# A change to a kernel

A Trainium2 kernel in raw Bass. Each change is traced through the code before it is run; then its result is given, and at the end why.

## The inputs

The reference program's inputs, by name, type and shape:

~~~text
x: float32 [6250, 32]
src: int32 [106250]
dst: int32 [106250]
edge_attr_3: float32 [106250, 3]
L0_gnn_g: float32 [32, 192]
L0_gnn_mu: float32 [6, 3]
L0_gnn_sigma: float32 [6, 3]
L0_gnn_root: float32 [32, 32]
L0_gnn_bias: float32 [32]
L1_gnn_W1_l: float32 [32, 64]
L1_gnn_b1: float32 [64]
L1_gnn_W1_r: float32 [32, 64]
L1_gnn_W2_l: float32 [64, 32]
L1_gnn_b2: float32 [32]
L1_gnn_W2_r: float32 [64, 32]
L2_gnn_stn1_w: float32 [125, 1, 64]
L2_gnn_stn1_b: float32 [64]
L2_gnn_stn2_w: float32 [125, 64, 64]
L2_gnn_stn2_b: float32 [64]
L2_gnn_stn3_w: float32 [64, 64]
L2_gnn_stn3_b: float32 [64]
L2_gnn_stn4_w: float32 [64, 3]
L2_gnn_stn4_b: float32 [3]
L2_gnn_conv_w: float32 [125, 32, 32]
L2_gnn_conv_b: float32 [32]
L3_gnn_W_l_in: float32 [64, 32]
L3_gnn_b_l_in: float32 [64]
L3_gnn_W_r_in: float32 [64, 32]
L3_gnn_W_l_out: float32 [32, 64]
L3_gnn_b_l_out: float32 [32]
L3_gnn_W_r_out: float32 [32, 64]
~~~

## The kernel

This version passes the check below. Parts that the changes do not touch are left out, as marked.

~~~python
from contextlib import ExitStack
import numpy as np
import concourse.bass as bass
from concourse import mybir
F32 = mybir.dt.float32
I32 = mybir.dt.int32
I16 = mybir.dt.int16
BF16 = mybir.dt.bfloat16
F16 = mybir.dt.float16
ALU = mybir.AluOpType
ACT = mybir.ActivationFunctionType
AX = mybir.AxisListType
ENG = mybir.EngineType
ds = bass.ds
P = 128
N = 6250
E = 106250
C = 32
NB = -(-N // P)
NP = NB * P
EP, EJ = P, 832
# ... lines 22 to 28 left out
G = 4
R = 4
STEP = G * R
TILES_N = -(-((E + NB * (P - 1)) // P) // STEP) * STEP
# ... lines 33 to 35 left out
RUN = 8
PAYW = RUN // 2 + 1
QUADS = P // RUN
TILES_D = -(-((E + (RUN - 1) * NB * NB + NB * (P - RUN)) // P + 1) // STEP) * STEP
UBD = 6
NTD = -(-((E + (RUN - 1) * NB * NB + NB * (P - RUN)) // P + 1) // (UBD * G))
assert NTD * UBD * G <= TILES_D
DSETS = TILES_D * QUADS // P
SSETS = -(-(((E + (RUN - 1) * NB * NB) // RUN + NB * (P - 1)) // P + 1) // 16) * 16
RUNW = 112
assert NT * TURN == TILES_N and NT % 2 == 0
CELLS = 64
TILES_C = -(-((E + CELLS * (P - 1)) // P) // STEP) * STEP
TD = TILES_D + STEP
TC = TILES_C + G
AW = C + 1
PER_BANK = 512 // AW
ABANKS = -(-NB // PER_BANK)
PER_BANK2 = 512 // (2 * AW)
ABANKS2 = -(-NB // PER_BANK2)
MQ = 8
MAPLEN = MQ * P
assert max(TILES_C, TILES_N, TILES_D, SSETS) <= MAPLEN
KS, KD = 5, 3
KW = KS ** KD
KG = 6
XW = KG * C
FAR = float(1 << 20)
RLOC, RSRC, RDLOC, RATT, RFRAC, RROWR, RROWC, RBLK, RW = 0, 1, 2, 3, 6, 9, 10, 11, 12
MSRC, MLOC, MATT, MGAU, MFRAC, MROWR, MROWC, META = 0, 1, 2, 5, 11, 14, 15, 16
DREC = XW + META
SRC, LOC, ATT, NEWP, FRAC, ROWR, ROWC, DW = 0, 1, 2, 5, 8, 11, 12, 13
# ... lines 68 to 71 left out
def build(nc, A, out, debug=None):
    ctx = ExitStack()
    with ctx:
        uniq = [0]
        def sb_in(c, name, shape, dt=F32):
            uniq[0] += 1
            return c.enter_context(nc.sbuf_tensor(f"{name}_{uniq[0]}", shape, dt))
        phase_sems = []
        def sem_in(c, name):
            uniq[0] += 1
            phase_sems.append(nc.alloc_semaphore(f"{name}_{uniq[0]}"))
            return phase_sems[-1]
# ... lines 84 to 87 left out
        def dram(name, shape, dt=F32):
            return nc.dram_tensor(name, shape, dt).ap()
# ... lines 90 to 96 stand in the diff
        src_d = dram("src_d", (P * TILES_D,))
        run_ids = dram("run_ids", (P * SSETS, PAYW))
        loc_s = dram("loc_s", (SSETS * RUN * P,), BF16)
        F1, F2 = 64, 32
        cell1 = dram("cell1", (P * TC, F1 + 4))
# ... lines 102 to 104 left out
        iota_f = sb_in(ctx, "iota_f", [P, P])
        ident = sb_in(ctx, "ident", [P, P])
        ident_b = sb_in(ctx, "ident_b", [P, P], BF16)
        before = sb_in(ctx, "before", [P, P])
        ones = sb_in(ctx, "ones", [P, P])
        lane_c = sb_in(ctx, "lane_c", [P, 1])
# ... lines 111 to 114 left out
        maps = {k: sb_in(ctx, f"maps_{k}", [1, tiles], I32) for k, tiles in (
# ... lines 116 to 119 left out
        tick = nc.alloc_semaphore("tick")
        def bcast(ap, shape):
            return ap.to_broadcast(shape)
        def sort_bases(then, c, totals):
            tot_i, nt, st, endt = c["tot_i"], c["nt"], c["st"], c["endt"]
            bins = totals.shape[-1]
            then(nc.vector.tensor_scalar(tot_i[:, :], totals, float(P - 1), None, ALU.add))
            then(nc.vector.tensor_scalar(tot_i[:, :], tot_i[:, :], 7, None, ALU.arith_shift_right))
            then(nc.vector.tensor_copy(nt[:, :], tot_i[:, :]))
# ... lines 129 to 134 stand in the diff
            then(nc.vector.tensor_tensor(cmp[:, :, B], bcast(endt[:, B].unsqueeze(1), [P, MQ, bins]),
                                         bcast(tau[:, :].unsqueeze(2), [P, MQ, bins]), ALU.is_le))
            then(nc.vector.tensor_reduce(tb[:, :], cmp[:, :, B], AX.X, ALU.add))
            then(nc.vector.tensor_scalar(tb[:, :], tb[:, :], float(bins - 1), None, ALU.min))
            if tag[0] == "c":
                then(nc.vector.tensor_copy(tbi[:, :], tb[:, :]))
                then(nc.vector.tensor_scalar(c["d0"][:, :], tbi[:, :], 4, None, ALU.arith_shift_right))
                then(nc.vector.tensor_scalar(c["d1"][:, :], tbi[:, :], 2, None, ALU.arith_shift_right))
# ... lines 143 to 160 stand in the diff
        def count_bins(v, c, key, bins):
            marks = c["marks"]
            for b in range(bins):
                if b >= 2:
                    v.wait_ge(c["counted"], b - 1)
                nc.vector.tensor_scalar(marks[b % 2][:, :], key, iota_f[:, b:b + 1], None, ALU.is_equal).then_inc(c["marked"], 1)
            nc.vector.memset(c["rank"][:, :], NOWHERE).then_inc(c["kept"], 1)
# ... lines 168 to 178 left out
        def keep_ranks(v, then, c, key, bins, tiles, row_out):
            marks, rank, pos, lane, half = c["marks"], c["rank"], c["pos"], c["lane"], c["rank"].shape[1] // 2
            def keep(b):
                v.wait_ge(c["ranked"], b + 1)
                v.wait_ge(c["kept"], b + 1)
# ... lines 184 to 226 left out
        def rank_pe(pe, c, bins):
            marks, half = c["marks"], c["rank"].shape[1] // 2
            pe.wait_ge(c["carried"], 1)
            for b in range(bins):
                pe.wait_ge(c["marked"], bins + b + 1)
                if b >= 2:
                    pe.wait_ge(c["kept"], b)
                for h in range(2):
                    at = ps[:, 4 + 2 * (b % 2) + h, 0:half]
# ... lines 236 to 239 left out
        def sort_pe(pe, c, bins):
            count_pe(pe, c, bins)
            pe.wait_ge(c["spread"], 1)
# ... lines 243 to 256 stand in the diff
            s["marks"] = [sb_in(c, f"mark{n}", [P, cols], BF16) for n in range(2)]
            s["parts"] = sb_in(c, "parts", [P, cols], F16)
# ... lines 259 to 270 left out
        def sort_consts(then, s):
# ... lines 272 to 276 left out
            then(nc.vector.tensor_tensor(s["twice"][:, :], ident[:, 0:CELLS], ident[:, CELLS:P], ALU.add))
            then(nc.vector.scalar_tensor_tensor(out=place[:, :], in0=ident[:, 0:CELLS], scalar=float(P), in1=ident[:, CELLS:P],
# ... lines 279 to 285 stand in the diff
        def cells_dve(then, pseudo, i0, frac, key):
            then(nc.vector.tensor_scalar(frac, pseudo, float(KS - 1), None, ALU.mult))
            then(nc.vector.tensor_scalar(i0, frac, 1.0, None, ALU.is_ge))
            then(nc.vector.scalar_tensor_tensor(out=i0, in0=frac, scalar=2.0, in1=i0, op0=ALU.is_ge, op1=ALU.add))
            then(nc.vector.scalar_tensor_tensor(out=i0, in0=frac, scalar=3.0, in1=i0, op0=ALU.is_ge, op1=ALU.add))
# ... lines 291 to 296 left out
        def chain(v, sem):
            at = [0]
            def then(ins):
                at[0] += 1
                ins.then_inc(sem, 1)
                v.wait_ge(sem, at[0])
# ... lines 303 to 332 left out
        def blank_tables(eng, sem, tables):
            parts, filled = 8, 0
            for table, pad, tiles in tables:
                groups = tiles // 2
                view = table.rearrange("(p t u) w -> p t (u w)", p=P, u=2)
# ... lines 338 to 351 left out
        with ExitStack() as c:
            src_i = sb_in(c, "src_i", [EP, EJ], I32)
            dst_i = sb_in(c, "dst_i", [EP, EJ], I32)
            att = sb_in(c, "att", [EP, EJ, 3])
            key = sb_in(c, "key", [EP, EJ])
# ... lines 357 to 409 left out
                def _(pool):
                    nc.gpsimd.iota(iota_i[:, :], [[1, P]], 0, 0).then_inc(s_io, 1)
                    nc.gpsimd.iota(lane_i[:, :], [[0, 1]], 0, 1).then_inc(s_io, 1)
                    nc.gpsimd.iota(tau_i[:, :], [[1, MQ]], 0, MQ).then_inc(s_io, 1)
                @block.tensor
                def _(pe):
                    sort_pe(pe, srt["r"], 50)
                    sort_pe(pe, srt["c1"], CELLS)
# ... lines 418 to 484 left out
                def _(act):
                    scatter_feed(act, rings, rec_n[:, :, RROWR], rec_n[:, :, :], 0, True)
                    act.wait_ge(s_var, 1)
                    nc.scalar.activation(std[:, :], var[:, :], ACT.Sqrt).then_inc(s_std, 1)
                    with act.Fori(1, NTURN) as i:
                        scatter_feed(act, rings, rec_n[:, :, RROWR], rec_n[:, :, :], i, False)
                @block.gpsimd
                def _(pool):
                    scatter_pool(pool, rings, rec_r, P * TILES_N)
# ... lines 494 to 560 left out
        NI, NID = TILES_N // STEP, TILES_D // STEP
# ... lines 562 to 568 left out
        def one_hot(oh, rec, t, word):
            return hot_of(oh, rec[:, ds(t, G), word])
        def block_ids(eng, key, t, top, count=G):
            _, ids = nc.values_load_multi_w_load_instructions(
                maps[key][0:1, ds(t, count)], engines=[eng], min_val=0, max_val=top,
                skip_runtime_bounds_check_because="the map's entries are bounded where it is made")
            return ids
        def place_by_runs(row_d):
            COLS = TILES_N
# ... lines 578 to 596 left out
                    def _(sp):
                        sp.dma_start(rec_s[:, :, :].rearrange("p t w -> p (t w)"), rec_r.rearrange("(p t) w -> p (t w)", p=P)).then_inc(s_ld, 16)
                        sp.dma_start(tb_i[:, :], map_dram["r"].rearrange("(p q) -> p q", q=MQ)).then_inc(s_ld, 16)
                        sp.dma_start(map_i[:, :], bcast(map_dram["r"].unsqueeze(0), [CELLS, MAPLEN])).then_inc(s_ld, 16)
                        sort_sp(sp, w, "d", "d")
                        sort_sp(sp, w2, "s", "s")
                        sp.wait_ge(s_ld, 48)
# ... lines 604 to 684 left out
        def split_planes(then, to, rows, rest, t=None):
# ... lines 686 to 700 left out
        def layer_norm(hT, kept=None, planes=None):
# ... lines 702 to 758 left out
                    def _(sp):
                        sp.wait_ge(s_h, 1)
# ... lines 761 to 777 left out
        def send_runs(planes):
            W = RUNW
            RING = 4
            UNROLL = 16
            HU = UNROLL // 2
# ... lines 783 to 787 left out
            with ExitStack() as c:
                loc, hot = sb_in(c, "loc", [P, 2, HU, RUN * P], BF16), sb_in(c, "hot", [P, RING, RUN * P], BF16)
# ... lines 790 to 792 left out
                s_hot, s_pick, s_fill, s_idx = (sem_in(c, n) for n in ("hot", "picked", "filled", "indexed"))
                with nc.Block() as block:
# ... lines 795 to 829 left out
                    def _(act):
                        def body(i, first):
                            for m in range(UNROLL):
                                k, u = i * UNROLL + m, m // HU
                                if m % HU == 0:
                                    if not first:
                                        act.wait_ge(sent[u], 16 * HU * i)
                                    nc.scalar.copy(idx[:, u, :], to_run[:, ds(i * UNROLL + m, HU)]).then_inc(s_idx, 1)
                                act.wait_ge(s_pick, k + 1 + RING)
                                nc.scalar.copy(rec[:, m, :].bitcast(BF16).rearrange("p (h w) -> p h w", h=2),
                                               ps[:, 2 * (m % RING):2 * (m % RING) + 2, 0:HR * W]).then_inc(s_fill, 1)
                        turns(act, TURNS, body)
                    @block.gpsimd
                    def _(pool):
                        last_row = nc.gpsimd.to_reg(DSETS * P - 1)
                        with pool.Fori(0, TURNS) as i:
                            for m in range(UNROLL):
                                u = m // HU
                                if m % HU == 0:
                                    pool.wait_ge(s_idx, 2 * i + u + 1)
                                    nc.gpsimd.sem_inc(tick, 1)
                                if m % 2 == 0:
                                    pool.wait_ge(s_fill, i * UNROLL + m + 2 + RING)
                                    nc.gpsimd.sem_inc(tick, 1)
# ... lines 854 to 856 left out
                                    bounds_check=last_row, oob_is_err=False).then_inc(sent[u], 16)
                        for u in range(2):
# ... lines 859 to 993 stand in the diff
                for b in range(DSETS):
# ... lines 995 to 999 left out
        def source_runs(pay, idx):
# ... lines 1001 to 1004 left out
            with ExitStack() as c:
# ... lines 1006 to 1008 left out
                loc, none = sb_in(c, "loc", [P, DSETS, RUN]), sb_in(c, "none", [P, DSETS, RUN])
                number, number_f = sb_in(c, "number", [P, DSETS], I32), sb_in(c, "number_f", [P, DSETS])
                map_i, of_tile = (h1[0:CELLS, MAPLEN * n:MAPLEN * n + TILES_D] for n in (1, 2))
                map_i = map_i.bitcast(I32)
                sel, shift = sb_in(c, "sel", [P, CH, CELLS]), sb_in(c, "shift", [P, DSETS])
                quads = sb_in(c, "quads", [CELLS, 2, CH * RUN, QUADS])
                locs, loc_tile = sb_in(c, "locs", [P, TILES_D]), sb_in(c, "loc_tile", [P, 8, P], BF16)
# ... lines 1016 to 1027 stand in the diff
                        sp.dma_start(runs[:, :, :], src_d.rearrange("(b p i) -> p b i", p=P, i=RUN)).then_inc(s_io, 16)
                        sp.wait_ge(s_empty, 2)
                        sp.dma_start(run_ids.rearrange("(p b) w -> p (b w)", p=P), empty[:, :, :].rearrange("p b w -> p (b w)")).then_inc(s_far, 16)
                        sp.wait_ge(s_loc_kept, 1)
                        sp.dma_start(loc_d.rearrange("(q p l) -> p q l", q=8, l=P), loc_tile[0:QT, :, :]).then_inc(s_locs_out, 16)
                        sp.wait_ge(s_io, 32)
# ... lines 1034 to 1039 stand in the diff
                    @block.tensor
                    def _(pe):
# ... lines 1042 to 1045 left out
                        pe.wait_ge(s_locs, 1)
                        for q in range(8):
                            tr = nc.tensor.transpose(ps[0:QT, 6 + q // 4, (q % 4) * P:(q % 4 + 1) * P], locs[:, q * QT:(q + 1) * QT], ident[:, :])
                        tr.then_inc(s_loc_turned, 1)
                        pe.wait_ge(s_kept, 1)
# ... lines 1051 to 1060 left out
                    def _(act):
                        act.wait_ge(s_tile, 1)
                        for ch, (b0, nb) in enumerate(chunks):
                            if ch >= 2:
                                act.wait_ge(s_shift, ch - 1)
                            nc.scalar.copy(quads[:, ch % 2, 0:nb * RUN, :],
                                           bcast(of_tile[:, b0 * RUN:(b0 + nb) * RUN].unsqueeze(2), [CELLS, nb * RUN, QUADS])).then_inc(s_quads, 1)
# ... lines 1068 to 1118 left out
                    def _(sp):
                        sp.dma_start(back[:, :, :], run_ids.rearrange("(b p) w -> p b w", p=P)).then_inc(s_io, 16)
                        sp.wait_ge(s_kept, 1)
                        sp.dma_start(loc_s.rearrange("(q r p) -> r q p", r=P, p=P), by_set[:, :, :]).then_inc(s_io, 16)
                        sp.wait_ge(s_io, 32)
# ... lines 1124 to 1134 left out
                    def _(pe):
                        pe.wait_ge(s_loc, 1)
                        for q in range(FULL_Q):
                            tr = nc.tensor.transpose(turned[:, q * P:(q + 1) * P], loc[:, q * P:(q + 1) * P], ident_b[:, :])
                        tr.then_inc(s_turned, 1)
# ... lines 1140 to 1143 left out
        def product(bank, rows, terms, sem=None):
# ... lines 1145 to 1153 left out
        def turn(bank, y, rows, sem):
            for j in range(7):
                tr = nc.tensor.transpose(ps[:, bank, j * rows:(j + 1) * rows], y[0:rows, j * P:(j + 1) * P], ident[0:rows, 0:rows])
            tr.then_inc(sem, 1)
# ... lines 1158 to 1164 left out
        def post_hidden(acc, h_nm, mean, wl, wr, b_in, vl, vr, b_out, planes, t_nm=None):
# ... lines 1166 to 1254 left out
        def post_rows(acc, mean, bias=None):
# ... lines 1256 to 1260 left out
                    def _(sp):
                        if bias is not None:
                            sp.dma_start(b_row[:, :], bcast(bias.unsqueeze(0), [P, C])).then_inc(s_b, 16)
                            sp.wait_ge(s_b, 16)
# ... lines 1265 to 1320 left out
                def then(ins):
                    at[0] += 1
                    ins.then_inc(k, 1)
                    v.wait_ge(k, 4 * ch + at[0])
# ... lines 1325 to 1342 left out
                    def _(sp):
                        sp.wait_ge(s_z, 2)
                        for to, what in ((bt[:, :], column(b1)), (w3[:, :], w_in), (b3[:, :], column(b_in)), (w4[:, 0:KD], w_out),
                                         (b4[:, 0:KD], bcast(b_out.unsqueeze(0), [P, KD]))):
                            sp.dma_start(to, what).then_inc(s_w, 16)
                        sp.wait_ge(s_w, 80)
# ... lines 1349 to 1369 left out
                    def _(act):
                        for e in range(2 * NCH):
                            act.wait_ge(s_low, e + 1)
                            nc.scalar.activation(low[:, :], low[:, :], ACT.Exp).then_inc(s_exp, 1)
# ... lines 1374 to 1838 left out
                s_hot = sem_in(c, "hot")
# ... lines 1840 to 1846 left out
                def through_zeros(first):
                    for q in range(ABANKS2):
                        mm = nc.tensor.matmul(ps[:, q, :], zero[:, 0:P], zero[:, :], start=first, stop=not first)
                    return mm
                with nc.Block() as block:
                    @block.sync
                    def _(sp):
                        with sp.Fori(0, TURNS) as i:
                            for m in range(UNROLL):
                                k, n = i * UNROLL + m, m % RING
                                sp.wait_ge(s_sum, k + 1)
                                sp.dma_start(got[:, n, :, :].rearrange("p g w -> p (g w)"), view[:, ds(k * G * W, G * W)]).then_inc(s_got[n], 16)
                    @block.scalar
                    def _(act):
                        with act.Fori(0, TURNS) as i:
                            for m in range(UNROLL):
                                k, n = i * UNROLL + m, m % RING
                                act.wait_ge(s_got[n], 16 * (2 * i + m // RING + 1))
                                nc.scalar.copy(part[:, n, :, 0, :], got[:, n, :, :]).then_inc(s_msg, 1)
# ... lines 1866 to 1908 left out
        def sum_messages(msgs, F, acc, beside):
            W = F + 1
            PITCH = 2 * AW
            RING = 10
            UNROLL = 2 * RING
# ... lines 1914 to 1925 left out
                def through_zeros(first):
                    for q in range(ABANKS2):
                        mm = nc.tensor.matmul(ps[:, q, :], zero[:, 0:P], zero[:, :], start=first, stop=not first)
                    return mm
                with nc.Block() as block:
                    @block.sync
                    def _(sp):
                        with sp.Fori(0, TURNS) as i:
                            for m in range(UNROLL):
                                k, n = i * UNROLL + m, m % RING
                                sp.wait_ge(s_sum, k + 1)
                                sp.dma_start(got[:, n, :, :].rearrange("p g w -> p (g w)"), view[:, ds(k * G * W, G * W)]).then_inc(s_got[n], 16)
                    @block.scalar
                    def _(act):
                        beside["act"](act)
                    @block.gpsimd
                    def _(pool):
                        beside["pool"](pool)
# ... lines 1944 to 1982 left out
            s["hot"], s["turned"], s["copied"], s["picked"] = (sem_in(c, n) for n in ("hot", "turned", "copied", "picked"))
# ... lines 1984 to 1991 left out
                    tr = nc.tensor.transpose(ps[:, m % 2, g * P:(g + 1) * P], s["oh"][:, m, g, :], ident[:, :])
# ... lines 1993 to 1995 left out
            nc.tensor.sem_inc(s["picked"], R)
# ... lines 1997 to 2025 left out
                    def _(sp):
                        load_weights(sp, s_w)
                        blank_tables(sp, s_blank, blank)
                    @block.vector
                    def _(v):
                        pick_hot(v, s, 0, 0, 0)
                        with v.Fori(0, NID) as i:
                            for n in range(R):
                                pick_hot(v, s, i * R + n + 1, i * STEP + (n + 1) * G, (n + 1) % R)
                    @block.tensor
                    def _(pe):
                        nc.tensor.sem_inc(filled, R)
                        pick_pe(pe, s, nodes, F, pitch, filled)
# ... lines 2039 to 2217 left out
        def place_cells(blank):
            T = slice(0, TILES_D)
            with ExitStack() as c:
                w = sort_own(c, sort_shared(c, TILES_D))
                i0, key, key_b = sb_in(c, "i0", [P, TILES_D, KD]), sb_in(c, "key", [P, TILES_D]), sb_in(c, "key_b", [P, TILES_D], BF16)
                k, s_blank = sem_in(c, "chain"), sem_in(c, "blanked")
                with nc.Block() as block:
                    @block.sync
                    def _(sp):
                        sort_sp(sp, w, "c2", "c")
                    @block.scalar
                    def _(act):
                        blank_tables(act, s_blank, blank)
                    @block.tensor
                    def _(pe):
                        sort_pe(pe, w, CELLS)
                    @block.vector
                    def _(v):
                        then = chain(v, k)
                        sort_consts(then, w)
                        new = rd[:, T, NEWP:NEWP + KD]
# ... lines 2239 to 2249 left out
        with ExitStack() as d:
            acc = sb_in(d, "acc", [KW + 1, NP])
            source_order_pass(acc, A["L2_gnn_stn1_w"].rearrange("k a o -> (k a) o"), A["L2_gnn_stn1_b"], h1[:, :], row_d)
# ... lines 2253 to 2258 stand in the diff
                for c2 in range(2):
                    sp.dma_start(w_sb[c2 * F1:(c2 + 1) * F1, 0:(KW - 1) * F1].rearrange("i (k o) -> i k o", o=F1),
                                 A["L2_gnn_stn2_w"][c2:c2 + KW - 1].rearrange("k i o -> i k o")).then_inc(sem, 16)
            acc = sb_in(d, "acc", [P, NB, AW])
# ... lines 2263 to 2266 left out
        with ExitStack() as c:
            acc_nm, t_nm = sb_in(c, "acc_nm", [P, NB, AW]), sb_in(c, "t_nm", [P, NB * 4])
            h_nm = sb_in(c, "h_rows", [P, NB, C + 1])
            planes = sb_in(c, "planes", [P, NB, RUNW], BF16)
            layer_norm(None, h_nm, planes)
            next_phase()
            with ExitStack() as d:
# ... lines 2274 to 2277 left out
                sums = sb_in(d, "sums", [P, NB, F1 + 1])
# ... lines 2279 to 2294 left out
        with ExitStack() as c:
# ... lines 2296 to 2311 left out
            with ExitStack() as d:
                acc = sb_in(d, "acc", [P, NB, AW])
# ... lines 2314 to 2316 left out
        with ExitStack() as c:
            acc_nm, h_nm = sb_in(c, "acc_nm", [P, NB, AW]), sb_in(c, "h_rows", [P, NB, C + 1])
            planes = sb_in(c, "planes", [P, NB, RUNW], BF16)
# ... lines 2320 to 2331 left out
            s_out = sem_in(c, "stored")
            with nc.Block() as block:
                @block.sync
                def _(sp):
                    full = N // P
                    sp.dma_start(out[0:full * P, :].rearrange("(b p) f -> p b f", p=P), x_nm[:, 0:full, :]).then_inc(s_out, 16)
                    sp.dma_start(out[full * P:N, :], x_nm[0:N - full * P, full, :]).then_inc(s_out, 16)
                    sp.wait_ge(s_out, 32)
# ... lines 2340 to 2360 left out
~~~

## The check

Each version is built for the chip and then run in the instruction-level simulator with its race detector on. The run must end, and the outputs must be finite and agree with the reference within bounds. A version can fail by a data race, a semaphore race, a deadlock, NaN or inf, wrong values, a read of memory that it has not written, or a refusal by the build. The simulator fills memory that was never written with NaN and refuses most reads of bytes that still belong to an earlier tile.

## Change 1, to the kernel above

~~~diff
--- before.py
+++ after.py
@@ -90,7 +90,7 @@
         ps = ctx.enter_context(nc.psum_tensor("ps", [P, 8, 512], F32))
         rec_d = dram("rec_d", (P * TILES_D, DREC))
         rec_r = dram("rec_r", (P * TILES_N, RW))
-        map_dram = {k: dram(f"map_{k}", (MAPLEN,), I32) for k in ("d", "da", "r", "ra", "s", "c1", "c2")}
+        map_dram = {k: dram(f"map_{k}", (MAPLEN,), I32) for k in ("d", "da", "db", "r", "ra", "s", "c1", "c2")}
         QW = C + 1 + 4
         run_rows = dram("run_rows", (P * TILES_D, RUNW // 2))
         loc_d = dram("loc_d", (P * TILES_D,), BF16)
@@ -129,6 +129,17 @@
             then(nc.vector.tensor_tensor_scan(out=endt[:, :], data0=ones[:, 0:bins], data1=nt[:, :], initial=0.0,
                                               op0=ALU.mult, op1=ALU.add))
             then(nc.vector.tensor_tensor(st[:, :], endt[:, :], nt[:, :], ALU.subtract))
+        def psum_address(then, c, tb, to, sets):
+            up = c["up"]
+            per, banks = (PER_BANK2, ABANKS2) if sets == 2 else (PER_BANK, ABANKS)
+            then(nc.vector.tensor_scalar(up[:, :], tb[:, :], float(per), None, ALU.is_ge))
+            for q in range(2, banks):
+                then(nc.vector.scalar_tensor_tensor(out=up[:, :], in0=tb[:, :], scalar=float(q * per), in1=up[:, :],
+                                                    op0=ALU.is_ge, op1=ALU.add))
+            then(nc.vector.tensor_scalar(up[:, :], up[:, :], float(512 - per * sets * AW), None, ALU.mult))
+            then(nc.vector.scalar_tensor_tensor(out=up[:, :], in0=tb[:, :], scalar=float(sets * AW), in1=up[:, :],
+                                                op0=ALU.mult, op1=ALU.add))
+            then(nc.vector.tensor_copy(to[:, :], up[:, :]))
         def sort_map(then, c, tag, bins):
             B, endt = slice(0, bins), c["endt"]
             cmp, tb, tbi = c["cmp"], c["tb"], c["tbi"]
@@ -143,18 +154,11 @@
                 then(nc.vector.scalar_tensor_tensor(out=tb[:, :], in0=c["d0"][:, :], scalar=5.0, in1=tb[:, :],
                                                     op0=ALU.mult, op1=ALU.add))
                 then(nc.vector.tensor_tensor(tb[:, :], tb[:, :], c["d1"][:, :], ALU.add))
-            elif tag != "s":
-                tba, up = c["tba"], c["up"]
-                sets = 2 if tag == "r" else 1
-                per, banks = (PER_BANK2, ABANKS2) if sets == 2 else (PER_BANK, ABANKS)
-                then(nc.vector.tensor_scalar(up[:, :], tb[:, :], float(per), None, ALU.is_ge))
-                for q in range(2, banks):
-                    then(nc.vector.scalar_tensor_tensor(out=up[:, :], in0=tb[:, :], scalar=float(q * per), in1=up[:, :],
-                                                        op0=ALU.is_ge, op1=ALU.add))
-                then(nc.vector.tensor_scalar(up[:, :], up[:, :], float(512 - per * sets * AW), None, ALU.mult))
-                then(nc.vector.scalar_tensor_tensor(out=up[:, :], in0=tb[:, :], scalar=float(sets * AW), in1=up[:, :],
-                                                    op0=ALU.mult, op1=ALU.add))
-                then(nc.vector.tensor_copy(tba[:, :], up[:, :]))
+            elif tag == "r":
+                psum_address(then, c, tb, c["tba"], 2)
+            elif tag == "d":
+                psum_address(then, c, tb, c["tba"], 1)
+                psum_address(then, c, tb, c["tbb"], 2)
             nc.vector.tensor_copy(tbi[:, :], tb[:, :]).then_inc(c["mapped"], 1)
         def halves_of(t):
             return t.rearrange("p (h j) -> p h j", h=2)
@@ -243,14 +247,15 @@
             nc.tensor.matmul(ps[:, 2, 0:CELLS], ones[0:CELLS, :], c["diag"][:, :], start=True, stop=True).then_inc(c["summed"], 1)
             rank_pe(pe, c, bins)
         def sort_sp(sp, c, tag, key):
-            made = [(tag, key, c["tbi"])] + ([(tag + "a", key + "a", c["tba"])] if tag in ("r", "d") else [])
+            made = [(tag, c["tbi"])] + ([(tag + "a", c["tba"])] if tag in ("r", "d") else []) + ([("db", c["tbb"])] if tag == "d" else [])
+            kept = [(tag, key)] + ([(tag + "a", key + "a")] if tag in ("r", "d") else [])
             sp.wait_ge(c["mapped"], 1)
-            for t, _, m in made:
+            for t, m in made:
                 sp.dma_start(map_dram[t].rearrange("(p q) -> p q", q=MQ), m[:, :]).then_inc(c["stored"], 16)
             sp.wait_ge(c["stored"], 16 * len(made))
-            for t, to, _ in made:
+            for t, to in kept:
                 sp.dma_start(maps[to][:, :], map_dram[t][0:maps[to].shape[1]].rearrange("(a q) -> a q", a=1)).then_inc(c["stored"], 16)
-            sp.wait_ge(c["stored"], 32 * len(made))
+            sp.wait_ge(c["stored"], 16 * (len(made) + len(kept)))
         def sort_shared(c, cols):
             s = {k: sb_in(c, k, [P, cols]) for k in ("rank", "total", "seen")}
             s["pos"], s["lane"] = sb_in(c, "pos", [P, cols], I32), sb_in(c, "lane", [P, cols], I32)
@@ -279,7 +284,7 @@
                                                 op0=ALU.mult, op1=ALU.add))
         def sort_own(c, shared):
             s = dict(shared)
-            s["tbi"], s["tba"] = sb_in(c, "tbi", [P, MQ], I32), sb_in(c, "tba", [P, MQ], I32)
+            s["tbi"], s["tba"], s["tbb"] = (sb_in(c, k, [P, MQ], I32) for k in ("tbi", "tba", "tbb"))
             s.update({k: sem_in(c, k) for k in ("marked", "counted", "kept", "spread", "summed", "carried", "ranked",
                                                 "mapped", "stored")})
             return s
@@ -859,135 +864,165 @@
                             pool.wait_ge(sent[u], 16 * HU * TURNS)
         def sum_runs(acc, planes=None):
             W = RUNW
+            GS = 8
+            RING = 6
+            TURNS = TILES_D // (GS * RING)
+            HALF_TURN = RING // 2
+            K = TURNS * RING
+            PAIR = 2 * AW
+            assert TURNS * RING * GS == TILES_D
             view = run_rows.rearrange("(t p) w -> p t w", p=P)
-            sums = ps[:, 0:ABANKS, :].rearrange("p b n -> p (b n)")
+            sums = ps[:, 0:ABANKS2, :].rearrange("p b n -> p (b n)")
             with ExitStack() as c:
-                got, oh = sb_in(c, "got", [P, R, G, W // 2]), sb_in(c, "oh", [P, R, G, P], BF16)
+                got, oh = sb_in(c, "got", [P, RING, GS, W // 2]), sb_in(c, "oh", [P, RING, GS, P], BF16)
                 zero = sb_in(c, "zero", [P, 512], BF16)
-                part = [got[:, n, :, :].bitcast(BF16) for n in range(R)]
-                s_got = [sem_in(c, f"got{n}") for n in range(R)]
+                part = [got[:, n, :, :].bitcast(BF16) for n in range(RING)]
+                s_got = [sem_in(c, f"got{n}") for n in range(RING)]
                 s_hot, s_sum, s_closed, s_zero, s_kept = (sem_in(c, n) for n in ("hot", "summed", "closed", "zeroed", "kept"))
                 if planes is not None:
-                    table = sb_in(c, "table", [P, ABANKS * 512], BF16)
+                    table = sb_in(c, "table", [P, ABANKS2 * 512], BF16)
                     s_table = sem_in(c, "table")
-                    loc, node_hot = sb_in(c, "loc", [P, R, G * P], BF16), sb_in(c, "node_hot", [P, R, G * P], BF16)
-                    both = sb_in(c, "both", [P, R, G, 2, KD])
-                    s_loc = [sem_in(c, f"loc{n}") for n in range(R)]
-                    s_node, s_pick, s_here, s_there, s_new = (sem_in(c, n) for n in ("node_hot", "picked", "here", "there", "new"))
+                    loc, node_hot = sb_in(c, "loc", [P, RING, GS * P], BF16), sb_in(c, "node_hot", [P, RING, GS * P], BF16)
+                    here, there = (sb_in(c, n, [P, RING, GS, KD]) for n in ("here", "there"))
+                    s_loc = [sem_in(c, f"loc{n}") for n in range(RING)]
+                    s_node, s_pick, s_here, s_part, s_there, s_with, s_new = (sem_in(c, n) for n in (
+                        "node_hot", "picked", "here", "there_part", "there", "with_here", "new"))
                 def through_zeros(first):
-                    for q in range(ABANKS):
+                    for q in range(ABANKS2):
                         mm = nc.tensor.matmul(ps[:, q, :], zero[:, 0:P], zero[:, :], start=first, stop=not first)
                     return mm
                 with nc.Block() as block:
                     @block.sync
                     def _(sp):
-                        with sp.Fori(0, NID) as i:
-                            for n in range(R):
-                                k, t = i * R + n, i * STEP + n * G
+                        with sp.Fori(0, TURNS) as i:
+                            for n in range(RING):
+                                k = i * RING + n
                                 if planes is not None:
-                                    sp.wait_ge(s_node, k + 1)
-                                    sp.dma_start(loc[:, n, :], bcast(loc_d[ds(t * P, G * P)].unsqueeze(0), [P, G * P])).then_inc(s_loc[n], 16)
                                     sp.wait_ge(s_there, k + 1)
                                 sp.wait_ge(s_sum, k + 1)
-                                sp.dma_start(got[:, n, :, :], view[:, ds(t, G), :]).then_inc(s_got[n], 16)
+                                sp.dma_start(got[:, n, :, :], view[:, ds(k * GS, GS), :]).then_inc(s_got[n], 16)
                     @block.scalar
                     def _(act):
                         if planes is None:
                             return
-                        for q in range(ABANKS):
-                            b0, nb = q * PER_BANK, min(PER_BANK, NB - q * PER_BANK)
-                            nc.scalar.copy(table[:, q * 512:q * 512 + nb * AW].rearrange("p (b w) -> p b w", w=AW)[:, :, 0:12],
+                        for q in range(ABANKS2):
+                            b0, nb = q * PER_BANK2, min(PER_BANK2, NB - q * PER_BANK2)
+                            nc.scalar.copy(table[:, q * 512:q * 512 + nb * PAIR].rearrange("p (b w) -> p b w", w=PAIR)[:, :, 0:12],
                                            planes[:, b0:b0 + nb, 3 * AW:3 * AW + 12]).then_inc(s_table, 1)
+                        with act.Fori(0, TURNS) as i:
+                            for n in range(RING):
+                                k = i * RING + n
+                                act.wait_ge(s_pick, k + 1)
+                                nc.scalar.dma_start(loc[:, n, :], bcast(loc_d[ds(k * GS * P, GS * P)].unsqueeze(0),
+                                                                        [P, GS * P])).then_inc(s_loc[n], 16)
                     @block.tensor
                     def _(pe):
-                        def pick(i, n, at):
-                            k = i * R + n
-                            pe.wait_ge(s_node, k + 1 + R)
-                            pe.wait_ge(s_here, k + 1)
-                            for g in range(G):
-                                mm = nc.tensor.matmul(ps[:, 6 + n % 2, g * 12:(g + 1) * 12], node_hot[:, n, g * P:(g + 1) * P],
-                                                      table[:, ds(at[g], 12)], start=True, stop=True)
-                            mm.then_inc(s_pick, 1)
-                        def turn(i, last):
-                            at = block_ids(ENG.PE, "da", i * STEP, ABANKS * 512 - AW, STEP if last or planes is None else STEP + G)
-                            for n in range(R):
-                                k = i * R + n
-                                if planes is not None and not (last and n == R - 1):
-                                    pick(i + (n + 1) // R, (n + 1) % R, at[(n + 1) * G:(n + 2) * G])
+                        pe.wait_ge(s_zero, 1)
+                        through_zeros(True)
+                        nc.tensor.sem_inc(s_sum, RING)
+                        if planes is not None:
+                            nc.tensor.sem_inc(s_pick, RING)
+                            pe.wait_ge(s_table, ABANKS2)
+                        with pe.Fori(0, TURNS) as i:
+                            for n in range(RING):
+                                k, of = i * RING + n, n % HALF_TURN * GS
+                                if n % HALF_TURN == 0:
+                                    at = block_ids(ENG.PE, "db", k * GS, ABANKS2 * 512 - PAIR, HALF_TURN * GS)
+                                if planes is not None:
+                                    pe.wait_ge(s_node, k + 1)
+                                    pe.wait_ge(s_here, k + 1)
+                                    for g in range(GS):
+                                        mm = nc.tensor.matmul(ps[:, 7, n % 2 * 128 + g * 12:n % 2 * 128 + (g + 1) * 12],
+                                                              node_hot[:, n, g * P:(g + 1) * P], table[:, ds(at[of + g], 12)],
+                                                              start=True, stop=True)
+                                    mm.then_inc(s_pick, 1)
                                 pe.wait_ge(s_got[n], 16 * (i + 1))
                                 pe.wait_ge(s_hot, k + 1)
-                                for g in range(G):
-                                    for q in range(3):
-                                        mm = nc.tensor.matmul(sums[:, ds(at[n * G + g], AW)], oh[:, n, g, :], part[n][:, g, q * AW:(q + 1) * AW],
-                                                              start=False, stop=False)
+                                for g in range(GS):
+                                    nc.tensor.matmul(sums[:, ds(at[of + g], PAIR)], oh[:, n, g, :], part[n][:, g, 0:PAIR],
+                                                     start=False, stop=False)
+                                    mm = nc.tensor.matmul(sums[:, ds(at[of + g], AW)], oh[:, n, g, :], part[n][:, g, PAIR:PAIR + AW],
+                                                          start=False, stop=False)
                                 mm.then_inc(s_sum, 1)
-                        pe.wait_ge(s_zero, 1)
-                        through_zeros(True)
-                        nc.tensor.sem_inc(s_sum, R)
-                        if planes is not None:
-                            nc.tensor.sem_inc(s_pick, R)
-                            pe.wait_ge(s_table, ABANKS)
-                            pick(0, 0, block_ids(ENG.PE, "da", 0, ABANKS * 512 - AW))
-                        with pe.Fori(0, NID - 1) as i:
-                            turn(i, False)
-                        turn(NID - 1, True)
-                        pe.wait_ge(s_sum, NID * R + R)
+                        pe.wait_ge(s_sum, K + RING)
                         through_zeros(False).then_inc(s_closed, 1)
                     @block.vector
                     def _(v):
-                        def node(i, n):
-                            k = i * R + n
-                            v.wait_ge(s_loc[n], 16 * (i + 1))
-                            v.wait_ge(s_pick, k + 1)
-                            nc.vector.tensor_scalar(node_hot[:, n, :], loc[:, n, :], lane_c[:, 0:1], None, ALU.is_equal).then_inc(s_node, 1)
-                        def hot(i, n):
-                            v.wait_ge(s_sum, i * R + n + 1)
-                            one_hot(oh[:, n, :, :], rd, i * STEP + n * G, LOC).then_inc(s_hot, 1)
-                        def coordinates(i, n):
-                            k = i * R + n
-                            v.wait_ge(s_new, 2 * i + 2)
-                            v.wait_ge(s_got[n], 16 * (i + 1))
-                            nc.vector.tensor_reduce(both[:, n, :, 1, :],
-                                                    part[n][:, :, 3 * AW:3 * AW + 12].rearrange("p g (q f) -> p g f q", q=3)[:, :, 0:KD, :],
-                                                    AX.X, ALU.add).then_inc(s_there, 1)
-                            v.wait_ge(s_pick, k + 1 + R)
-                            nc.vector.tensor_reduce(both[:, n, :, 0, :],
-                                                    ps[:, 6 + n % 2, 0:G * 12].rearrange("p (g q f) -> p g f q", g=G, q=3)[:, :, 0:KD, :],
+                        def hots(i, n):
+                            k = i * RING + n
+                            if planes is not None:
+                                v.wait_ge(s_loc[n], 16 * (i + 1))
+                                v.wait_ge(s_pick, k + 1)
+                                nc.vector.tensor_scalar(node_hot[:, n, :], loc[:, n, :], lane_c[:, 0:1], None, ALU.is_equal).then_inc(s_node, 1)
+                            v.wait_ge(s_sum, k + 1)
+                            nc.vector.tensor_tensor(oh[:, n, :, :], bcast(iota_f[:, :].unsqueeze(1), [P, GS, P]),
+                                                    bcast(rd[:, ds(k * GS, GS), LOC].unsqueeze(2), [P, GS, P]), ALU.is_equal).then_inc(s_hot, 1)
+                        def keep_here(i, n):
+                            k = i * RING + n
+                            v.wait_ge(s_pick, k + 1 + RING)
+                            v.wait_ge(s_with, k + 1)
+                            at = n % 2 * 128
+                            nc.vector.tensor_reduce(here[:, n, :, :],
+                                                    ps[:, 7, at:at + GS * 12].rearrange("p (g q f) -> p g f q", g=GS, q=3)[:, :, 0:KD, :],
                                                     AX.X, ALU.add).then_inc(s_here, 1)
-                            if n == R - 1:
-                                new, att = (rd[:, ds(i * STEP, STEP), w:w + KD] for w in (NEWP, ATT))
-                                here, there = (both[:, :, :, q, :].rearrange("p r g f -> p (r g) f") for q in range(2))
-                                v.wait_ge(s_here, k + 3)
-                                nc.vector.tensor_tensor(new, here, att, ALU.add).then_inc(s_new, 1)
-                                v.wait_ge(s_new, 2 * i + 3)
-                                v.wait_ge(s_there, k + 1 + R)
-                                nc.vector.tensor_tensor(new, new, there, ALU.subtract).then_inc(s_new, 1)
-                        def turn(i, last):
-                            for n in range(R):
-                                if planes is not None and not (last and n >= R - 2):
-                                    node(i + (n + 2) // R, (n + 2) % R)
-                                if not (last and n == R - 1):
-                                    hot(i + (n + 1) // R, (n + 1) % R)
-                                if planes is not None:
-                                    coordinates(i, n)
                         nc.vector.memset(zero[:, :], 0.0).then_inc(s_zero, 1)
-                        if planes is not None:
-                            nc.vector.sem_inc(s_node, R)
+                        if planes is None:
+                            with v.Fori(0, TURNS) as i:
+                                for n in range(RING):
+                                    hots(i, n)
+                        else:
+                            AHEAD = 3
+                            def turn(i, last):
+                                for n in range(RING):
+                                    if not last or n + AHEAD < RING:
+                                        hots(i + (n + AHEAD) // RING, (n + AHEAD) % RING)
+                                    keep_here(i, n)
                             nc.vector.sem_inc(s_here, 2)
-                            nc.vector.sem_inc(s_there, R)
-                            nc.vector.sem_inc(s_new, 2)
-                            node(0, 0)
-                            node(0, 1)
-                        hot(0, 0)
-                        with v.Fori(0, NID - 1) as i:
-                            turn(i, False)
-                        turn(NID - 1, True)
+                            for n in range(AHEAD):
+                                hots(0, n)
+                            with v.Fori(0, TURNS - 1) as i:
+                                turn(i, False)
+                            turn(TURNS - 1, True)
                         v.wait_ge(s_closed, 1)
-                        for q in range(ABANKS):
-                            nb = min(PER_BANK, NB - q * PER_BANK)
-                            nc.vector.tensor_copy(acc[:, q * PER_BANK:q * PER_BANK + nb, :],
-                                                  ps[:, q, 0:nb * AW].rearrange("p (b w) -> p b w", w=AW)).then_inc(s_kept, 1)
-                        v.wait_ge(s_kept, ABANKS)
+                        for q in range(ABANKS2):
+                            nb = min(PER_BANK2, NB - q * PER_BANK2)
+                            nc.vector.tensor_copy(acc[:, q * PER_BANK2:q * PER_BANK2 + nb, :],
+                                                  ps[:, q, 0:nb * PAIR].rearrange("p (b w) -> p b w", w=PAIR)[:, :, 0:AW]).then_inc(s_kept, 1)
+                        for q in range(ABANKS2):
+                            nb = min(PER_BANK2, NB - q * PER_BANK2)
+                            to = acc[:, q * PER_BANK2:q * PER_BANK2 + nb, :]
+                            v.wait_ge(s_kept, q + 1)
+                            nc.vector.tensor_tensor(to, to, ps[:, q, 0:nb * PAIR].rearrange("p (b w) -> p b w", w=PAIR)[:, :, AW:PAIR],
+                                                    ALU.add).then_inc(s_kept, 1)
+                        v.wait_ge(s_kept, 2 * ABANKS2)
+                    @block.gpsimd
+                    def _(pool):
+                        if planes is None:
+                            return
+                        nc.gpsimd.sem_inc(s_there, RING)
+                        nc.gpsimd.sem_inc(s_part, RING)
+                        nc.gpsimd.sem_inc(s_with, RING)
+                        nc.gpsimd.sem_inc(s_new, 1)
+                        with pool.Fori(0, TURNS) as i:
+                            for n in range(RING):
+                                k = i * RING + n
+                                new, att = (rd[:, ds(k * GS, GS), w:w + KD] for w in (NEWP, ATT))
+                                pool.wait_ge(s_got[n], 16 * (i + 1))
+                                nc.gpsimd.sem_inc(tick, 1)
+                                pool.wait_ge(s_new, k + 1)
+                                hi, mid, lo = (part[n][:, :, 3 * AW + 4 * q:3 * AW + 4 * q + KD] for q in range(3))
+                                nc.gpsimd.tensor_tensor(there[:, n, :, :], hi, mid, ALU.add).then_inc(s_part, 1)
+                                pool.wait_ge(s_part, k + 1 + RING)
+                                nc.gpsimd.sem_inc(tick, 1)
+                                nc.gpsimd.tensor_tensor(there[:, n, :, :], there[:, n, :, :], lo, ALU.add).then_inc(s_there, 1)
+                                pool.wait_ge(s_here, k + 3)
+                                nc.gpsimd.sem_inc(tick, 1)
+                                nc.gpsimd.tensor_tensor(new, here[:, n, :, :], att, ALU.add).then_inc(s_with, 1)
+                                pool.wait_ge(s_with, k + 1 + RING)
+                                nc.gpsimd.sem_inc(tick, 1)
+                                pool.wait_ge(s_there, k + 1 + RING)
+                                nc.gpsimd.tensor_tensor(new, new, there[:, n, :, :], ALU.subtract).then_inc(s_new, 1)
+                        pool.wait_ge(s_new, K + 1)
         def job_send_ids(pay, idx, sent, blank, s_blank):
             def pool(eng):
                 last_row = nc.gpsimd.to_reg(P * SSETS - 1)
@@ -1016,12 +1051,14 @@
                 empty = sb_in(c, "empty", [P, SSETS, PAYW])
                 k, s_srcs, s_turned, s_kept, s_io, s_ld, s_num, s_tile, s_shift, s_took, s_empty, s_far, s_quads = (sem_in(c, n) for n in (
                     "chain", "srcs", "turned", "kept", "stored", "loaded", "number", "of_tile", "shift", "taken", "emptied", "far", "quads"))
-                s_locs, s_loc_turned, s_loc_kept, s_locs_out = (sem_in(c, n) for n in ("locs", "locs_turned", "locs_kept", "locs_stored"))
+                s_locs, s_loc_turned, s_loc_kept, s_locs_out, s_map = (sem_in(c, n) for n in (
+                    "locs", "locs_turned", "locs_kept", "locs_stored", "map_loaded"))
                 OFF = 3 * 512
                 with nc.Block() as block:
                     @block.sync
                     def _(sp):
                         sp.dma_start(map_i, bcast(map_dram["d"][0:TILES_D].unsqueeze(0), [CELLS, TILES_D])).then_inc(s_ld, 16)
+                        sp.dma_start(maps["db"][:, :], map_dram["db"][0:TILES_D].rearrange("(a q) -> a q", a=1)).then_inc(s_map, 16)
                         sp.wait_ge(s_kept, 1)
                         sp.dma_start(src_d.rearrange("(q p l) -> p q l", q=8, l=P), by_tile[0:QT, :, :]).then_inc(s_io, 16)
                         sp.wait_ge(s_io, 16)
@@ -1034,6 +1071,7 @@
                         sp.wait_ge(s_ld, 16)
                         sp.wait_ge(s_far, 16)
                         sp.wait_ge(s_locs_out, 16)
+                        sp.wait_ge(s_map, 16)
                     @block.gpsimd
                     def _(pool):
                         nc.gpsimd.iota(number[:, :], [[P, DSETS]], 0, 1).then_inc(s_num, 1)
@@ -2253,6 +2291,7 @@
         early.close()
         next_phase()
         rd = sb_in(ctx, "rd", [P, TD, DW])
+        maps["db"] = sb_in(ctx, "maps_db", [1, TILES_D], I32)
         with ExitStack() as d:
             w_sb = sb_in(d, "w_stn2", [P, WS * F1])
             def load_weights(sp, sem):
~~~

### Trace

1. Hunks in order.
- `map_dram` gains "db".
- `psum_address` is split out. Tag "d" also fills `tbb` with `sets=2`.
- `sort_sp` stores three maps for "d" and reloads two, on `stored`.
- `sort_own` adds `tbb`.
- `sum_runs` gets `GS=8`, `RING=6` and sums in banks 0 to `ABANKS2`-1. The pick moves from `ps[:, 6 + n % 2]` to `ps[:, 7]` at `n % 2 * 128`. The `loc` DMA moves to ScalarE. A new GpSimd block uses `here`, `there`, `s_part`, `s_with`.
- `source_runs` loads `maps["db"]` on `s_map` and waits for it.
- `maps["db"]` is allocated in `ctx`.

2. Constants.
- NB = 49, AW = 33, PAIR = 66, PER_BANK2 = 512 // 66 = 7, ABANKS2 = 7. Sums take banks 0 to 6, and only bank 7 remains.
- TILES_D: 106250 + 7·2401 + 49·120 = 128937. 128937 // 128 + 1 = 1008, already a multiple of 16.
- TURNS = 1008 // 48 = 21 and K = 126. 21·48 = 1008, so the assert holds.

3. Map values. With `sets=2` the address is tb·66 + (tb // 7)·(512 − 462 = 50). Block 48 gives 3168 + 300 = 3468. The bound is 3584 − 66 = 3518, and 3468 + 66 = 3534 stays inside bank 6. The table copy puts block b0 + j at q·512 + j·66, the same addresses, and the pick reads only the 12 columns written there. The two `psum_address` calls share `up`, and `then` waits after every instruction, so the second starts after the copy into `tba` completes.

4. `sort_sp` for "d": three stores, wait 48; two loads, wait 16·5 = 80. For "r" the waits are 32 and 64, for "s" 16 and 32. Each wait equals every increment issued so far, so no partial count meets it. `tbb` is finished before the increment of `mapped`. `map_dram["db"]` is stored before the wait at 48. `maps["db"]` is loaded in `source_runs` and closed by `sp.wait_ge(s_map, 16)`. The order of the phase calls is left out. Each turn loads 24 ids twice; the register budget of the loader is not shown.

5. The `got` ring. The load of item k waits `s_there >= k+1` and `s_sum >= k+1`. Both are seeded with 6, so item 6 needs 7, which is the last read of item 0 by each reader. For GpSimd, `lo` is read by the instruction that increments `s_there`, and `hi`, `mid` were read earlier behind `s_part`. Item 125 needs 126, met by item 119 in the same slot 5. Readers wait `s_got[n] >= 16*(i+1)`, one semaphore per slot. The ring closes.

6. The `loc` ring. The old wait on `s_node` is replaced by `act.wait_ge(s_pick, k + 1)`, seeded with 6. Can load 6 overwrite slot 0 before `node_hot` 0 has read it? Load 6 needs `s_pick` 7, which is pick 0, and pick 0 waits `s_node >= 1`, the completion of that read. `s_node` is now unseeded, so k+1 is the right count. `node_hot` slot reuse waits on the same `s_pick` value, and `oh` reuse waits `s_sum >= k+1`. All three hold.

7. Deadlock check. VectorE runs hots 0, 1, 2, then hots 3, keep 0, hots 4, keep 1, and so on.
- hots 3 needs only seeds.
- keep 0 needs `s_pick` 7, pick 0, which needs `s_node` 1 and `s_here` 1 from the seed of 2.
- hots 6 needs pick 0 and sum 0. It is issued after keep 2, which needs pick 2, which needs keep 0.
- GpSimd item k needs `s_here >= k+3`, which is keep k. keep k needs `s_with >= k+1`, item k−6.
- In the last turn n = 0, 1, 2 issue hots 123 to 125 and keeps run to 125. The final waits are `s_sum` 132, `s_new` 127 and `s_kept` 14, all reached.
Every wait points backward, so no cycle forms.

8. GpSimd operands. `part`, `there`, `here` and `rd` are all SBUF. Consecutive dependent instructions are separated by `s_part`, `s_with`, `s_there` and `s_new`. The write to `there` slot n waits `s_new >= k+1` with seed 1, so item k−1 is complete. Offsets 99, 103, 107 are bf16 element offsets and element aligned. VectorE reads the `LOC` word of `rd` while GpSimd writes `NEWP` words, which are disjoint bytes.

9. Sums. Each bank is opened by `through_zeros(True)` over all 512 columns, so data is zero and the bits are set. Later matmuls with `start=False` add. Planes 0 and 1 land in 66 columns, and plane 2 adds onto the first 33. The picks use `start=True` in bank 7 and clear only that bank's bits. The final copy takes columns 0:33 and the add takes 33:66 with a single PSUM input, after `s_closed` and `s_kept >= q+1`. The total is all three planes.

10. Bank 7. The writer is `ps[:, 7, n % 2 * 128 + g * 12:...]`, covering columns 0 to 95 for even items and 128 to 223 for odd items. The reader is `ps[:, 7, at:at + GS * 12]` in `keep_here`. Does anything keep pick k+1 apart from keep k?
- Pick k waits `s_here >= k+1` with seed 2. Pick 1 needs 2, met by the seed. Pick 2 needs 3, which is keep 0. So pick k waits only for keep k−2.
- keep 0 waits `s_pick >= 7`, pick 0 only, and `s_with >= 1`, a seed.
- Pick 1 also waits `s_node >= 2`, raised by hots 1 in the prologue, before keep 0 is issued.
- TensorE between pick 0 and pick 1 runs sum 0, which waits `s_got[0]` and `s_hot >= 1`. Neither depends on keep 0.
- In the other direction, keep 0 does not wait `s_pick >= 8`.
Pick 1 and keep 0 are therefore unordered. The same holds for pick 64 and keep 63, and for pick 125 and keep 124.

11. Do disjoint columns save it? The Trainium skill, "PSUM — Partial Sum Buffer", states that two engines on one bank and quadrant at once collide even at different addresses, and that guards go by bank, not by address. Both accesses span all 128 partitions of bank 7. The removed code had the same two-deep seed but alternated banks 6 and 7, so the unordered pair never shared a bank. Bank 6 now belongs to the sums, and the double buffer sits in one bank: a TensorE write and a VectorE read of bank 7 with no semaphore between them.

12. Remaining place: space. New SBUF per partition is `got` 6·8·56·4 = 10752 bytes, `oh`, `loc` and `node_hot` 12288 each, `table` 7168 and `maps_db` 4032. The other live tensors are left out, so the total cannot be formed.

13. Weighing. Maps, rings, counts, operands and arithmetic close on printed lines. The one open fault is the unordered pair on bank 7. It exists on every item from pick 1 onward whenever `planes` is passed to `sum_runs`; those call sites are left out, but the branch supplies `NEWP`, which `place_cells` uses. A build refusal for space or registers would come earlier but does not follow from printed lines. The forecast is a PSUM bank conflict reported as a data race at pick 1 against keep 0.

Verdict before the run: it fails with a data race (chance of passing: 22 in 100).

### Result

The version failed with a data race.

~~~text
PsumBankConflict: PSUM bank conflict (core 0): DVE READ(ps) and the earlier PE WRITE(ps) both use PSUM bank 7, partitions 0-31, and nothing orders them: the earlier instruction is PE instruction #18366 and engine DVE is only synchronized with PE instructions through #18342.
Prior Instruction I-22989 :  PE Matmult out=[dt.float32@ps_set+3796:[[4096, 128], [1, 12]]] in=[dt.bfloat16@table_514_set:R[PE_tmp_22987][[3584, 128], [1, 12]], dt.bfloat16@node_hot_517_set+1920:[[6144, 128], [1, 128]]] start_tensor_calc=True stop_tensor_calc=True tile_size=(128, 128) tile_position=(0, 0)  update:S[picked_527]++1
Current Instruction I-23536 : DVE TensorReduce wait:S[with_here_531]>=R[DVE_tmp_23533] out=[dt.float32@here_518_set:[[144, 128], [1, 24]]] in=[dt.float32@ps_set+3584:[[4096, 128], [12, 8], [1, 3], [4, 3]]] op=AluOpType.add axis=AxisListType.X  update:S[here_528]++1
~~~

## Trying a fix

Step 10 found it. PE's output at 3796 is 3584 + 128 + 7·12, an odd item's last pick; DVE reads the even slot at 3584. Instructions #18342 to #18366 span 16 sum and 8 pick matmuls. Pick k must wait for keep k−1, since only bank 7 remains.

~~~diff
--- before.py
+++ after.py
@@ -931,5 +931,5 @@
                                 if planes is not None:
                                     pe.wait_ge(s_node, k + 1)
-                                    pe.wait_ge(s_here, k + 1)
+                                    pe.wait_ge(s_here, k + 2)
                                     for g in range(GS):
                                         mm = nc.tensor.matmul(ps[:, 7, n % 2 * 128 + g * 12:n % 2 * 128 + (g + 1) * 12],
~~~

With the seed of 2, pick 0 still starts and pick 1 needs keep 0, so TensorE writes and VectorE reads of bank 7 alternate. Pick 125 needs 127, reached by keep 124. keep k needs pick k and GpSimd item k−6; hots k+3 needs pick and sum k−3, so every wait points backward. No semaphore or space is added. The remaining risk is a later fault that the first one hid. Chance of passing: 84 in 100.

The patched version passed the check.

The pass confirms that the new count orders TensorE and VectorE on bank 7 and that no further fault that the check can see stood behind the first; it was not run on a chip. The patch cures the fault. It gives up the overlap of pick k+1 with keep k, so `n % 2 * 128` no longer buys a double buffer. "Pick k must wait for keep k−1" is too strong: ordering the picks and keeps by pairs would also do.

## Why change 1 failed

Rule, from the Trainium skill, "PSUM — Partial Sum Buffer": two engines must be ordered per bank and quadrant, even on disjoint columns.

The original kernel had the same seed of 2, but `ps[:, 6 + n % 2, ...]` put neighbouring items in different banks, so the unordered pair never met.

By the skill page, a chip would raise `PSUM_COLLISION` (status 1004) and mostly read wrong data when the two overlap; not run on one.

The trace in hindsight. Steps 10 and 11 decided it, and the conflict came in the forecast form.

One line of step 7 is not exact: hots 3 does not need only seeds, since it also waits `s_loc[3] >= 16`, the completion of load 3. That load waits only on the seed of `s_pick`, so the finding of no deadlock stands. The sizes in step 12 leave out `here` and `there`, 6·8·3·4 = 576 bytes each, and `tbb`; that the total cannot be formed still stands.

Steps 4, 12 and 13 rested on left-out lines: the phase order and the id loader's register budget, the SBUF total, and the call sites of `sum_runs`. The first result settles that the build accepted space and registers and that `planes` is passed. That run stopped at the conflict. The patched version ran to the end, which bears out the findings of steps 3 to 9 for values, counts and races, with the one wait tightened.

To carry over. When a change folds a PSUM double buffer from two banks into two column ranges of one bank, recount the semaphore that frees it, seed and wait together: unless another order keeps the two engines apart, the TensorE write of item k+1 has to wait for the VectorE read of item k.
